# A change to a kernel

A Trainium2 kernel in Tile for eight cores. Each change is traced through the code before it is run; then its result is given, and at the end why.

## The inputs

From the reference program:

~~~python
kernel_name = 'mk_decoder_preln_d1_seqx_r4_75b89a'
~~~

The reference program's inputs, by name, type and shape, before any split over the cores:

~~~text
x: bfloat16 [4, 512, 512]
ctx_1024: bfloat16 [4, 512, 256]
L0_attn_Wq: bfloat16 [512, 2048]
L0_attn_Wk: bfloat16 [512, 128]
L0_attn_Wv: bfloat16 [512, 128]
L0_attn_Wo: bfloat16 [2048, 512]
L0_xattn_in_proj_w: bfloat16 [512, 256]
L0_xattn_conv_w: bfloat16 [512, 1, 4]
L0_xattn_conv_b: bfloat16 [512]
L0_xattn_x_proj_w: bfloat16 [48, 512]
L0_xattn_dt_proj_w: bfloat16 [512, 16]
L0_xattn_dt_proj_b: bfloat16 [512]
L0_xattn_A_log: bfloat16 [512, 16]
L0_xattn_D: bfloat16 [512]
L0_ffn_gate_w: bfloat16 [32, 512]
L0_ffn_gate_bias: bfloat16 [32]
L0_ffn_fc1_w: bfloat16 [256, 512]
L0_ffn_fc2_w: bfloat16 [512, 256]
L0_ffn_w1: bfloat16 [32, 256, 256]
L0_ffn_w2: bfloat16 [32, 256, 256]
L0_ffn_shared_up_w: bfloat16 [1024, 512]
L0_ffn_shared_down_w: bfloat16 [512, 1024]
~~~

## The kernel

This version passes the check below.

~~~python
from contextlib import ExitStack
import numpy as np
import ml_dtypes
import concourse.bass as bass
from concourse import mybir
from concourse.libnrt import get_dma_mask_from_physical, logical_to_physical_core_id
F32 = mybir.dt.float32
BF = mybir.dt.bfloat16
F16 = mybir.dt.float16
I32 = mybir.dt.int32
AF = mybir.ActivationFunctionType
ALU = mybir.AluOpType
PSUM = bass.MemoryType.PSUM
POOL = mybir.EngineType.Pool
PAIR = ("core_a", "core_b")
ALL = ("core_a", "core_b", "hbm")
SCALE = float(1.0 / np.sqrt(128.0))
def input_shard_spec():
    return {
        "x": (PAIR, None, None),
        "ctx_1024": (PAIR, None, None),
        "L0_ffn_w1": (ALL, None, None),
        "L0_ffn_w2": (ALL, None, None),
        "L0_ffn_shared_up_w": (ALL, None),
        "L0_ffn_shared_down_w": (None, ALL),
    }
def _route(arm, peer):
    src = arm.logical
    dst = src - src % 8 + peer
    ps = logical_to_physical_core_id(src)
    pd = logical_to_physical_core_id(dst)
    return pd % 8, arm.pa.rid, get_dma_mask_from_physical(ps, pd)
def _consts():
    eye = np.eye(128, dtype=np.float32)
    mk = np.zeros((2, 128, 2, 128), np.float32)
    mk[0, :, 0] = eye
    mk[1, :, 1] = eye
    ic = np.zeros((128, 160), np.float32)
    ic[:, 0:128] = eye
    for n in range(32):
        ic[16 + n, 128 + n] = 1
        ic[80 + n, 128 + n] = 1
    return mk, ic
def _sz(dt):
    return 4 if dt == F32 else 2
def kernel(tc, ins, outs):
    nc = tc.nc
    out = outs[0]
    x = ins["x"]
    ctx = ins["ctx_1024"]
    W = {k.split("_", 2)[2] if k.startswith("L0_") else k: v for k, v in ins.items()}
    bf = ml_dtypes.bfloat16
    mk_np, ic_np = _consts()
    hS = nc.sync.partition_id() % 2
    own = bass.ds(hS, 1)
    oth = bass.ds(1 - hS, 1)
    hV = nc.vector.partition_id() % 2
    ownV = bass.ds(hV, 1)
    with ExitStack() as st:
        P = st.enter_context(tc.tile_pool(name="P", bufs=1))
        PS = st.enter_context(tc.tile_pool(name="PS", bufs=1, space=PSUM))
        DR = st.enter_context(tc.tile_pool(name="DR", bufs=1, space=bass.MemoryType.DRAM))
        nm = [0]
        def T(shape, dt, name, off, bufs=1):
            return P.tile(shape, dt, name=name, tag=name, bufs=bufs, offset=off)
        class Region:
            def __init__(self, base, size):
                self.p, self.end = base, base + size
            def __call__(self, shape, dt, name, bufs=1):
                n = _sz(dt) * int(np.prod(shape[1:]))
                n = (n + 31) // 32 * 32
                off = self.p
                self.p += n * bufs
                assert self.p <= self.end, (name, self.p, self.end)
                if bufs > 1:
                    return lambda: T(shape, dt, name, off, bufs)
                return T(shape, dt, name, off)
        def ps(tag, bufs, shape=(128, 512), dt=F32):
            nm[0] += 1
            return PS.tile(list(shape), dt, name=f"{tag}{nm[0]}", tag=tag, bufs=bufs)
        K = 1024
        base = [0]
        def region(size):
            size = int(size)
            r = base[0]
            base[0] += size
            return r, size
        cst = region(106.75 * K)
        rW, rA, rE, rM, rD, rX = (region(k * K) for k in (16, 16, 27, 10, 24, 8))
        C = Region(*cst)
        every = C([128, 8, 5120], BF, "every")
        gpar = C([128, 2, 2, 128], F32, "gpar")
        xdr = C([112, 512], F32, "xdr")
        gath = nc.dram_tensor("gath", [2, 8, 128, 512], BF).ap()
        cc = st.enter_context(
            tc.collective(
                replica_groups=[list(range(8))],
                shared_outs=[every[:], gpar[:], xdr[:], gath],
                sems=6,
            )
        )
        s_w, s_x, s_g, s_o = cc.sems[0], cc.sems[1], cc.sems[2:4], cc.sems[4:6]
        def cnt(src, dst):
            return bin(get_dma_mask_from_physical(
                logical_to_physical_core_id(src), logical_to_physical_core_id(dst)
            )).count("1")
        def pair_send(dst, srcs, sem, lat):
            for arm in tc.SwitchCoreId([POOL], n=128):
                r = arm.logical % 8
                tp, rid, mask = _route(arm, r ^ 1)
                cc.remote_dma(
                    dst, srcs[r % 2], remote_sem=sem, pid=tp, routing_id=rid, dma_engine_mask=mask
                )
                cc.wait_inc(sem, cnt(arm.logical ^ 1, arm.logical), acquire=[dst], expected_ns=lat)
        A = Region(rD[0] + 4 * K, 28 * K)
        D = Region(*rD)
        xnT = D([128, 4, 512], F16, "xnT")
        inw = A([128, 2, 256], BF, "inw")
        ctx_sb = A([128, 4, 256], BF, "ctx_sb")
        idc = C([128, 160], BF, "idc")
        xs = C([128, 2, 2, 512], BF, "xs")
        cw = C([128, 2, 4], BF, "cw")
        cb = C([128, 2], BF, "cb")
        xpw = A([48, 2, 128], BF, "xpw")
        dtw = C([128, 2, 112], BF, "dtw")
        dtb = C([128, 2], BF, "dtb")
        dpar = C([128, 2], BF, "dpar")
        alog = C([128, 2, 16], BF, "alog")
        wk = A([128, 4, 128], BF, "wk")
        wv = A([128, 4, 128], BF, "wv")
        nc.vector.memset(dtw[:], 0.0)
        blocks = lambda k, pat: W[k].rearrange(pat, two=2, p=128)[own]
        nc.scalar.dma_start(out=ctx_sb[:], in_=ctx[0].rearrange("(b p) m -> p b m", p=128))
        nc.scalar.dma_start(out=idc[:], in_=nc.inline_tensor(ic_np.astype(bf), name="c_id")[:, :])
        nc.sync.dma_start(out=inw[:], in_=blocks("in_proj_w", "(j two p) d -> two p j d"))
        nc.sync.dma_start(out=cw[:], in_=blocks("conv_w", "(j two p) o t -> two p j (o t)"))
        xv = x[0].rearrange("(j two p) d -> p j two d", two=2, p=128)
        for j in range(2):
            nc.scalar.dma_start(out=xs[:, j], in_=xv[:, j])
        nc.sync.dma_start(out=xpw[:], in_=blocks("x_proj_w", "r (j two p) -> two r j p"))
        nc.sync.dma_start(out=alog[:], in_=blocks("A_log", "(j two p) n -> two p j n"))
        nc.sync.dma_start(out=cb[:], in_=blocks("conv_b", "(j two p) -> two p j"))
        nc.sync.dma_start(out=dtw[:, :, 0:16], in_=blocks("dt_proj_w", "(j two p) r -> two p j r"))
        nc.sync.dma_start(out=dtb[:], in_=blocks("dt_proj_b", "(j two p) -> two p j"))
        nc.sync.dma_start(out=dpar[:], in_=blocks("D", "(j two p) -> two p j"))
        nc.sync.dma_start(out=wk[:], in_=W["Wk"].rearrange("(k p) e -> p k e", p=128))
        nc.sync.dma_start(out=wv[:], in_=W["Wv"].rearrange("(k p) e -> p k e", p=128))
        w1n = T([128, 4, 2, 256], BF, "w1n", rA[0] + 8 * K)
        w2n = T([128, 4, 2, 256], BF, "w2n", rA[0] + 12 * K)
        upn = T([128, 4, 128], BF, "upn", rA[0] + 5 * K)
        dnn = T([128, 4, 128], BF, "dnn", rA[0] + 6 * K)
        xn = T([128, 4, 512], F16, "xn", rE[0] + 18 * K)
        gb = C([128, 32], BF, "gb")
        mk = C([128, 2, 128], F32, "mk")
        WQ = W["Wq"].rearrange("(k p) e -> p k e", p=128)
        def wload(name, slot, src):
            t = T([128, 4, 512], BF, name, slot)
            nc.sync.dma_start(out=t[:], in_=src)
            return t
        WO = W["Wo"].rearrange("(k p) e -> p k e", p=128)
        nc.sync.dma_start(out=w1n[:], in_=W["w1"].rearrange("e (a p) l -> p e a l", p=128))
        nc.sync.dma_start(out=w2n[:], in_=W["w2"].rearrange("e (a p) l -> p e a l", p=128))
        nc.sync.dma_start(out=upn[:], in_=W["shared_up_w"].rearrange("p (k d) -> p k d", k=4))
        nc.sync.dma_start(out=dnn[:], in_=W["shared_down_w"].rearrange("(k p) i -> p k i", p=128))
        wqs = [wload(f"wq{k}", rW[0] + 4 * K * k, WQ[:, :, 512 * k : 512 * (k + 1)]) for k in (0, 1)]
        nc.sync.dma_start(out=gb[:], in_=W["gate_bias"][:].unsqueeze(0).to_broadcast([128, 32]))
        nc.sync.dma_start(out=mk[:], in_=nc.inline_tensor(mk_np, name="c_mk")[own])
        fc1T = C([128, 4, 256], BF, "fc1T")
        fc2T = C([128, 2, 512], BF, "fc2T")
        gwT = C([128, 4, 32], BF, "gwT")
        xdp = T([112, 512], F32, "xdp", rW[0] + 8 * K)
        st.enter_context(tc.manual_schedule(engines={
            mybir.EngineType.PE, mybir.EngineType.Activation, mybir.EngineType.DVE, POOL,
            mybir.EngineType.SP,
        }))
        V = nc.vector
        warm = T([128, 512], BF, "warm", rE[0] + 25 * K)
        V.memset(warm[:], 0.0)
        idb = idc[:, 0:128]
        idh = C([128, 128], F16, "idh")
        idf = C([128, 128], F32, "idf")
        cbf = C([128, 2], F32, "cbf")
        cwf = C([128, 2, 4], F32, "cwf")
        mhalf = C([128, 1], F32, "mhalf")
        V.memset(mhalf[:], -0.5)
        ctxT = [A([128, 512], BF, f"ctxT{m}") for m in range(2)]
        inT = A([128, 2, 256], BF, "inT")
        u = C([128, 2, 512], F32, "u")
        xh = A([128, 2, 515], BF, "xh")
        xl = A([128, 2, 515], BF, "xl")
        uh = A([128, 2, 512], BF, "uh")
        ul = A([128, 2, 512], BF, "ul")
        xpT = A([128, 2, 112], BF, "xpT")
        xd32 = A([112, 512], F32, "xd32")
        diag = A([128, 8, 128], BF, "diag")
        va = C([128, 4, 129], F16, "va")
        nc.gpsimd.memset(xh[:, :, 0:3], 0.0)
        nc.gpsimd.memset(xl[:, :, 0:3], 0.0)
        nc.gpsimd.memset(xpT[:], 0.0)
        nc.gpsimd.memset(va[:, :, 128:129], 1.0)
        def pe_busy(n):
            t = ps("y", 1)
            for _ in range(n):
                nc.tensor.matmul(t[:], lhsT=warm[:, 0:128], rhs=warm[:], start=True, stop=True)
        pe_busy(8)
        for m in range(2):
            t = ps("m", 3, (128, 512), BF)
            for b in range(4):
                nc.tensor.transpose(
                    t[:, b * 128 : (b + 1) * 128], ctx_sb[:, b, m * 128 : (m + 1) * 128], idb
                )
            (V.tensor_copy if m else nc.scalar.copy)(ctxT[m][:], t[:])
        t = ps("m", 3, (128, 2, 256), BF)
        for m in range(2):
            for b in range(2):
                nc.tensor.transpose(
                    t[:, m, b * 128 : (b + 1) * 128], inw[:, b, m * 128 : (m + 1) * 128], idb
                )
        V.tensor_copy(inT[:], t[:])
        pe_busy(4)
        xin = []
        for e in range(2):
            p = ps("bc", 2)
            xin.append(p)
            for k in range(2):
                nc.tensor.matmul(
                    p[:], lhsT=inT[:, k, e * 128 : (e + 1) * 128], rhs=ctxT[k][:],
                    start=(k == 0), stop=(k == 1),
                )
        pe_busy(2)
        V.tensor_copy(cwf[:], cw[:])
        nc.scalar.copy(xh[:, 0, 3:515], xin[0][:])
        nc.scalar.copy(xh[:, 1, 3:515], xin[1][:])
        for k in range(4):
            V.tensor_scalar(diag[:, k, :], idb, cwf[:, 0, k : k + 1], None, ALU.mult)
        nc.gpsimd.tensor_tensor(
            diag[:, 4:8], idb.unsqueeze(1).to_broadcast([128, 4, 128]),
            cwf[:, 1].unsqueeze(2).to_broadcast([128, 4, 128]), ALU.mult,
        )
        nc.gpsimd.tensor_copy(idf[:], idb)
        for e in range(2):
            V.tensor_tensor(xl[:, e, 3:515], xin[e][:], xh[:, e, 3:515], ALU.subtract)
        aexp = C([128, 2, 16], F32, "aexp")
        nc.scalar.activation(aexp[:], alog[:], AF.Exp)
        V.tensor_copy(cbf[:], cb[:])
        tx = ps("m", 3, (128, 2, 64), BF)
        for e in range(2):
            nc.tensor.transpose(tx[:, e, 0:48], xpw[:, e, :], idb[0:48, 0:48])
        qs = [ps("S", 2), ps("S", 2)]
        for e in range(2):
            i = 0
            for s in (xh, xl):
                for k in range(4):
                    nc.tensor.matmul(
                        qs[e][:], lhsT=diag[:, e * 4 + k, :], rhs=s[:, e, k : k + 512],
                        start=(i == 0), stop=(i == 7),
                    )
                    i += 1
            nc.scalar.activation(u[:, e, :], qs[e][:], AF.Silu, bias=cbf[:, e : e + 1])
        V.tensor_copy(xpT[:, :, 0:48], tx[:, :, 0:48])
        V.tensor_copy(xpT[:, :, 64:112], tx[:, :, 0:48])
        V.tensor_copy(idh[:], idb)
        f_s6 = C([128, 6], F32, "s6", 4)
        f_mv = C([128, 2], F32, "mv", 4)
        f_rs = C([128, 1], F32, "rs", 4)
        def ln_stats(src):
            s6, mv, rs = f_s6(), f_mv(), f_rs()
            V.bn_stats(s6[:], src)
            V.bn_aggr(mv[:], s6[:])
            V.tensor_scalar(mv[:, 1:2], mv[:, 1:2], 1e-5, None, ALU.add)
            nc.gpsimd.tensor_tensor(rs[:], mv[:, 1:2], mhalf[:], ALU.pow)
            return mv, rs
        LX = [(f_s6(), f_mv(), f_rs()) for _ in range(4)]
        for b in range(2):
            V.bn_stats(LX[b][0][:], xs[:, 0, b, :])
        dtT = C([112, 2, 128], BF, "dtT")
        for e in range(2):
            V.tensor_copy(uh[:, e, :], u[:, e, :])
            V.tensor_tensor(ul[:, e, :], u[:, e, :], uh[:, e, :], ALU.subtract)
            if e == 0:
                V.bn_stats(LX[2][0][:], xs[:, 1, 0, :])
        p = ps("m", 3)
        for e in range(2):
            for k, s in enumerate((uh, ul)):
                nc.tensor.matmul(
                    p[0:112, :], lhsT=xpT[:, e, :], rhs=s[:, e, :],
                    start=(e == 0 and k == 0), stop=(e == 1 and k == 1),
                )
        nc.scalar.copy(xdp[:], p[0:112, :])
        for arm in tc.SwitchCoreId([POOL], n=128):
            r = arm.logical % 8
            tp, rid, mask = _route(arm, r ^ 1)
            cc.remote_dma(xdr[:], xdp[:], remote_sem=s_x, pid=tp, routing_id=rid, dma_engine_mask=mask)
        V.bn_stats(LX[3][0][:], xs[:, 1, 1, :])
        V.tensor_copy(dtw[:, :, 64:80], dtw[:, :, 0:16])
        for s6, mv, rs in LX:
            V.bn_aggr(mv[:], s6[:])
        for s6, mv, rs in LX:
            V.tensor_scalar(mv[:, 1:2], mv[:, 1:2], 1e-5, None, ALU.add)
            nc.gpsimd.tensor_tensor(rs[:], mv[:, 1:2], mhalf[:], ALU.pow)
        mine = T([128, 5120], BF, "mine", rM[0])
        def ex_t(e):
            t = ps("m", 3, (128, 1024), BF)
            if e < 4:
                for kl in range(2):
                    for a in range(2):
                        for h, w in ((0, w1n), (512, w2n)):
                            nc.tensor.transpose(
                                t[:, h + kl * 256 + a * 128 : h + kl * 256 + (a + 1) * 128],
                                w[:, e, a, kl * 128 : (kl + 1) * 128], idb,
                            )
            else:
                for k in range(4):
                    nc.tensor.transpose(t[:, k * 128 : (k + 1) * 128], upn[:, k, :], idb)
                    nc.tensor.transpose(t[:, 512 + k * 128 : 512 + (k + 1) * 128], dnn[:, k, :], idb)
            return lambda eng: eng(mine[:, e * 1024 : (e + 1) * 1024], t[:])
        for e in (0, 1):
            ex_t(e)(nc.scalar.copy)
        t = ps("m", 3, (128, 2, 128), BF)
        for j in range(2):
            nc.tensor.transpose(t[0:112, j, :], dtw[:, j, :], idb)
        pe_busy(9)
        for arm in tc.SwitchCoreId([POOL], n=128):
            cc.wait_inc(s_x, cnt(arm.logical ^ 1, arm.logical), acquire=[xdr[:]], expected_ns=5000)
        for b in range(4):
            _, mv, rs = LX[b]
            V.tensor_scalar(
                xn[:, b, :], xs[:, b // 2, b % 2, :], mv[:, 0:1], rs[:], ALU.subtract, ALU.mult
            )
        V.tensor_copy(dtT[:], t[0:112, :, :])
        aneg = C([128, 2, 16], F32, "aneg")
        V.tensor_scalar(aneg[:], aexp[:], -1.0, None, ALU.mult)
        dtbf = C([128, 2], F32, "dtbf")
        V.tensor_copy(dtbf[:], dtb[:])
        dpf = C([128, 2], F32, "dpf")
        V.tensor_copy(dpf[:], dpar[:])
        for b in range(4):
            t = ps("m", 3, (128, 4, 128), F16)
            for k in range(4):
                nc.tensor.transpose(t[:, k, :], xn[:, b, k * 128 : (k + 1) * 128], idh[:])
            (V.tensor_copy if b % 2 else nc.scalar.copy)(xnT[:, :, b * 128 : (b + 1) * 128], t[:])
        kT = C([128, 512], F16, "kT")
        pk = ps("m", 3)
        for k in range(4):
            nc.tensor.matmul(pk[:], lhsT=wk[:, k, :], rhs=xnT[:, k, :], start=(k == 0), stop=(k == 3))
        pe_busy(6)
        xd = C([112, 512], BF, "xd")
        dt = T([128, 2, 512], F32, "dt", rX[0])
        dtu = T([128, 2, 512], F32, "dtu", rX[0] + 4 * K)
        E2 = Region(*rE)
        f_da = E2([128, 2, 256], F32, "da", 4)
        f_ss = E2([128, 2, 256], F32, "ss", 7)
        f_bs = E2([128, 1, 256], F32, "bs", 3)
        f_yt = lambda: T([128, 2, 256], F32, "yt", rE[0] + 8 * K + 14 * K + 3 * K)
        carry = C([128, 16, 2], F32, "carry")
        U = [dict() for _ in range(32)]
        y = [None, None]
        def lsl(i):
            c = i // 16
            return slice(c * 256, (c + 1) * 256)
        def sc_bc(i):
            u_ = [(0, i), (1, i - 2)]
            u_ = [(k, m) for k, m in u_ if 0 <= m < 32]
            bc = ps("bc", 2, (128, 2, 256))
            for k, m in u_:
                col = 128 + 16 * k + m % 16
                nc.tensor.matmul(
                    bc[:, k, :], lhsT=idc[0:112, col : col + 1].to_broadcast([112, 128]),
                    rhs=xd[:, lsl(m)], start=True, stop=True,
                )
            if i < 32:
                bs = f_bs()
                nc.scalar.copy(bs[:, 0, :], bc[:, 0, :])
                U[i]["bs"] = bs
            if i >= 2:
                U[i - 2]["c"] = bc
        def sc_da(i):
            da = f_da()
            U[i]["da"] = da
            for j in range(2):
                nc.scalar.activation(
                    da[:, j, :], dt[:, j, lsl(i)], AF.Exp, scale=aneg[:, j, i % 16 : i % 16 + 1]
                )
        def sc_db(i):
            ss = f_ss()
            U[i]["s"] = ss
            nc.gpsimd.tensor_tensor(
                ss[:], dtu[:, :, lsl(i)], U[i]["bs"][:].to_broadcast([128, 2, 256]), ALU.mult
            )
        f_pT = D([128, 4, 512], F16, "pT", 2)
        f_qT = D([128, 2, 256], F16, "qT", 2)
        f_o16 = D([128, 2, 2, 128], F16, "o16", 2)
        rcs = C([128, 32], F32, "rcs")
        rbad = C([128, 32], BF, "rbad")
        rbig = C([128, 32], BF, "rbig")
        nbf = C([1, 1], F32, "nbf")
        nbad = C([1, 1], I32, "nbad")
        mx = C([128, 1], F32, "mx")
        oTt = D([128, 16, 256], F16, "oT")
        H = [dict() for _ in range(8)]
        def at_q(hp, a):
            d = H[hp]
            wq = wqs[hp // 2]
            if a == 0:
                d["qp"] = ps("m", 3)
            p = d["qp"]
            for k in range(4):
                c = (hp % 2) * 256 + a * 128
                nc.tensor.matmul(
                    p[:, a * 256 : (a + 1) * 256], lhsT=wq[:, k, c : c + 128],
                    rhs=xqT[:, k, :, :], start=(k == 0), stop=(k == 3),
                )
            if a == 1:
                d["q"] = f_qT()
                nc.scalar.copy(d["q"][:], p[:].rearrange("p (a q) -> p a q", a=2))
        def at_s(hp, t4):
            d = H[hp]
            if t4 == 0:
                d["p"] = f_pT()
            s = ps("S", 2)
            nc.tensor.matmul(
                s[:], lhsT=kT[:, t4 * 128 : (t4 + 1) * 128], rhs=d["q"][:], start=True, stop=True
            )
            nc.scalar.activation(d["p"][:, t4, :], s[:], AF.Exp, scale=SCALE)
        def at_av(hp):
            d = H[hp]
            d["av"] = []
            for qb in range(2):
                av = ps("m", 3, (128, 2, 129))
                for a in range(2):
                    for t4 in range(4):
                        c = a * 256 + qb * 128
                        nc.tensor.matmul(
                            av[:, a, :], lhsT=d["p"][:, t4, c : c + 128], rhs=va[:, t4, :],
                            start=(t4 == 0), stop=(t4 == 3),
                        )
                d["av"].append(av)
        def at_norm(hp):
            d = H[hp]
            d["o"] = f_o16()
            for qb in range(2):
                rc = rcs[:, 4 * hp + 2 * qb : 4 * hp + 2 * qb + 2].unsqueeze(2)
                av = d["av"][qb]
                nc.vector.reciprocal(rc, av[:, :, 128:129])
                nc.vector.tensor_tensor(
                    d["o"][:, qb, :, :], av[:, :, 0:128], rc.to_broadcast([128, 2, 128]), ALU.mult
                )
        def at_t(hp):
            d = H[hp]
            t = ps("m", 3, (128, 4, 128), F16)
            for a in range(2):
                for qb in range(2):
                    nc.tensor.transpose(t[:, a * 2 + qb, :], d["o"][:, qb, a, :], idh[:])
            nc.scalar.copy(
                oTt[:, 2 * hp : 2 * hp + 2, :].rearrange("p a q -> p (a q)"),
                t[:].rearrange("p a q -> p (a q)"),
            )
        def sc_scan(i, j):
            ss, da = U[i]["s"], U[i]["da"]
            nc.vector.tensor_tensor_scan(
                ss[:, j, :], da[:, j, :], ss[:, j, :],
                0.0 if i < 16 else carry[:, i % 16, j : j + 1], ALU.mult, ALU.add,
            )
        def sc_carry(i):
            if i < 16:
                nc.gpsimd.tensor_copy(carry[:, i, :], U[i]["s"][:, :, 255])
        def sc_mul(i):
            ss = U[i]["s"]
            nc.vector.tensor_tensor(
                ss[:], ss[:], U[i]["c"][:, 1:2, :].to_broadcast([128, 2, 256]), ALU.mult
            )
        def sc_add(i):
            if i % (4 if i < 16 else 2):
                nc.gpsimd.tensor_tensor(U[i]["s"][:], U[i - 1]["s"][:], U[i]["s"][:], ALU.add)
        def sc_sum(i):
            w = 4 if i < 16 else 2
            if i % w == w - 1:
                n = i % 16
                if n == w - 1:
                    y[i // 16] = ps("y", 1, (128, 2, 256))
                nc.tensor.matmul(
                    y[i // 16][:], lhsT=idf[:], rhs=U[i]["s"][:], start=(n == w - 1), stop=(n == 15)
                )
        def step(i, extras, small=()):
            def few(k):
                for op in small[k] if small else ():
                    op()
            if i + 2 < 34:
                sc_bc(i + 2)
            if i + 2 < 32:
                sc_da(i + 2)
            if 0 <= i - 1 < 32:
                sc_carry(i - 1)
            if i + 1 < 32:
                sc_db(i + 1)
            if i < 32:
                sc_scan(i, 0)
            few(0)
            if i < 32:
                sc_scan(i, 1)
            few(1)
            if 0 <= i - 2 < 32:
                sc_add(i - 2)
            if 0 <= i - 1 < 32:
                sc_mul(i - 1)
            few(2)
            for f in extras:
                f()
            if 0 <= i - 3 < 32:
                sc_sum(i - 3)
        V.tensor_tensor(xd32[:], xdp[:], xdr[:], ALU.add)
        V.tensor_copy(xd[:], xd32[:])
        V.tensor_tensor(xd[64:112, :], xd32[64:112, :], xd[64:112, :], ALU.subtract)
        pdt = []
        for j in range(2):
            p = ps("m", 3)
            pdt.append(p)
            nc.tensor.matmul(p[:], lhsT=dtT[:, j, :], rhs=xd[:], start=True, stop=True)
        xqT = C([128, 4, 2, 128], F16, "xqT")
        for j in range(2):
            V.tensor_copy(
                xqT[:, :, j : j + 1, :],
                xnT[:].rearrange("p k (j two q) -> p k j two q", j=2, two=2)[:, :, j, ownV, :],
            )
        V.tensor_copy(kT[:], pk[:])
        nc.scalar.activation(dt[:, 0, :], pdt[0][:], AF.Softplus, bias=dtbf[:, 0:1])
        V.tensor_tensor(dtu[:, 0, :], dt[:, 0, :], u[:, 0, :], ALU.mult)
        sc_bc(0)
        nc.scalar.activation(dt[:, 1, :], pdt[1][:], AF.Softplus, bias=dtbf[:, 1:2])
        V.tensor_tensor(dtu[:, 1, :], dt[:, 1, :], u[:, 1, :], ALU.mult)
        sc_da(0)
        sc_bc(1)
        sc_db(0)
        sc_da(1)
        at_q(0, 0)
        at_q(0, 1)
        p = ps("m", 3)
        for b in range(4):
            for k in range(4):
                nc.tensor.matmul(
                    p[:, b * 128 : (b + 1) * 128], lhsT=xnT[:, k, b * 128 : (b + 1) * 128],
                    rhs=wv[:, k, :], start=(k == 0), stop=(k == 3),
                )
        nc.scalar.copy(va[:, :, 0:128], p[:].rearrange("p (b e) -> p b e", b=4))
        at_q(1, 0)
        at_q(1, 1)
        for k in (2, 3):
            wqs.append(wload(f"wq{k}", rW[0] + 4 * K * k, WQ[:, :, 512 * k : 512 * (k + 1)]))
        fc1n = T([128, 2, 512], BF, "fc1n", rA[0])
        fc2n = T([128, 4, 256], BF, "fc2n", rA[0] + 2 * K)
        gwn = T([32, 512], BF, "gwn", rA[0] + 4 * K)
        nc.sync.dma_start(out=fc1n[:], in_=W["fc1_w"].rearrange("(a p) d -> p a d", p=128))
        nc.sync.dma_start(out=fc2n[:], in_=W["fc2_w"].rearrange("(a p) d -> p a d", p=128))
        nc.sync.dma_start(out=gwn[:], in_=W["gate_w"][:, :])
        wos = [None] * 4
        def wo_load(k):
            wos[k] = wload(f"wo{k}", (rW if k < 2 else rA)[0] + 4 * K * k, WO[:, 4 * k : 4 * k + 4, :])
        A2 = Region(*rA)
        x1 = A2([128, 2, 512], F32, "x1")
        z = A2([128, 2, 512], F32, "z")
        x2 = A2([128, 2, 512], F32, "x2")
        f_nb = C([128, 1], F32, "nb", 2)
        OP = [None, None]
        def oproj(qb, lo, hi):
            if lo == 0:
                OP[qb] = ps("m", 3)
            for k in range(lo, hi):
                nc.tensor.matmul(
                    OP[qb][:], lhsT=oTt[:, k, qb * 128 : (qb + 1) * 128], rhs=wos[k // 4][:, k % 4, :],
                    start=(k == 0), stop=(k == 15),
                )
        LS = [None, None]
        def x1_a(qb):
            nc.vector.tensor_tensor(
                x1[:, qb : qb + 1, :], OP[qb][:].unsqueeze(1), xs[:, qb, ownV, :], ALU.add
            )
        def at_flag():
            nc.vector.tensor_scalar(rbig[:], rcs[:], 1.0, None, ALU.is_gt)
            nc.vector.scalar_tensor_tensor(rbad[:], rcs[:], 2.0**-25, rbig[:], ALU.is_lt, ALU.max)
            p = ps("m", 3, (128, 32))
            nc.tensor.matmul(p[0:1, :], lhsT=va[:, 0, 128:129], rhs=rbad[:], start=True, stop=True)
            nc.vector.tensor_reduce(nbf[:], p[0:1, :], mybir.AxisListType.X, ALU.add)
            nc.vector.tensor_copy(nbad[:], nbf[:])
        def at_safe():
            for hp in range(8):
                d = H[hp]
                wq = T([128, 4, 256], BF, f"wqr{hp}", rD[0])
                nc.scalar.dma_start(out=wq[:], in_=WQ[:, :, 256 * hp : 256 * (hp + 1)])
                qp = ps("m", 3)
                for a in range(2):
                    for k in range(4):
                        nc.tensor.matmul(
                            qp[:, a * 256 : (a + 1) * 256], lhsT=wq[:, k, a * 128 : (a + 1) * 128],
                            rhs=xqT[:, k, :, :], start=(k == 0), stop=(k == 3),
                        )
                d["q"] = f_qT()
                nc.scalar.copy(d["q"][:], qp[:].rearrange("p (a q) -> p a q", a=2))
                d["p"] = f_pT()
                for a in range(2):
                    for qb in range(2):
                        s = ps("S", 2)
                        nc.tensor.matmul(
                            s[:], lhsT=d["q"][:, a, qb * 128 : (qb + 1) * 128], rhs=kT[:],
                            start=True, stop=True,
                        )
                        nc.vector.tensor_reduce(mx[:], s[:], mybir.AxisListType.X, ALU.max)
                        nc.vector.tensor_scalar(mx[:], mx[:], -SCALE, None, ALU.mult)
                        pe = T([128, 512], F16, f"pe{hp}{a}{qb}", rD[0] + 2 * K)
                        nc.scalar.activation(pe[:], s[:], AF.Exp, bias=mx[:], scale=SCALE)
                        t = ps("m", 3, (128, 4, 128), F16)
                        for t4 in range(4):
                            nc.tensor.transpose(t[:, t4, :], pe[:, t4 * 128 : (t4 + 1) * 128], idh[:])
                        c = a * 256 + qb * 128
                        nc.vector.tensor_copy(d["p"][:, :, c : c + 128], t[:])
                at_av(hp)
                at_norm(hp)
                at_t(hp)
            for qb in range(2):
                oproj(qb, 0, 16)
                x1_a(qb)
        def at_check():
            bad = nc.values_load(
                nbad[0:1, 0:1], engines=[mybir.EngineType.PE, mybir.EngineType.Activation, mybir.EngineType.DVE, mybir.EngineType.SP],
                min_val=0, max_val=4096,
            )
            with tc.If(bad > 0):
                at_safe()
        def x1_s(qb):
            LS[qb] = ln_stats(x1[:, qb, :])
        def x1_b(qb):
            mv, rs = LS[qb]
            nb = f_nb()
            nc.vector.tensor_scalar(nb[:], mv[:, 0:1], rs[:], -1.0, ALU.mult, ALU.mult)
            nc.scalar.activation(z[:, qb, :], x1[:, qb, :], AF.Silu, bias=nb[:], scale=rs[:])
        f_g = A2([128, 2, 2, 128], F32, "g", 2)
        YT = [None, None]
        def fin_a(c):
            L = slice(c * 256, (c + 1) * 256)
            YT[c] = yt = f_yt()
            for j in range(2):
                nc.vector.scalar_tensor_tensor(
                    yt[:, j, :], u[:, j, L], dpf[:, j : j + 1], y[c][:, j, :], ALU.mult, ALU.add
                )
        def fin_b(c):
            L = slice(c * 256, (c + 1) * 256)
            G[c] = g = f_g()
            yt = YT[c]
            for j in range(2):
                nc.vector.tensor_tensor(
                    g[:, :, j, :], yt[:, j, :].rearrange("p (r l) -> p r l", r=2),
                    z[:, j, L].rearrange("p (r l) -> p r l", r=2), ALU.mult,
                )
            pair_send(gpar[:, c], (g[:, 1], g[:, 0]), s_g[c], 4000)
        D2 = Region(*rD)
        f_nf = D2([128, 512], F32, "nf", 1)
        f_nh = D2([128, 512], BF, "nh", 1)
        f_nl = D2([128, 512], BF, "nl", 1)
        f_nxT = D2([128, 4, 128], BF, "nxT", 2)
        f_nlT = D2([128, 4, 128], BF, "nlT", 2)
        f_hs = D2([128, 8, 128], BF, "hs", 2)
        f_rl = D2([128, 2, 2, 128], BF, "rl", 5)
        f_rw = D2([128, 2, 2, 128], BF, "rw", 2)
        f_xl = D2([128, 2, 128], BF, "xlT", 2)
        f_yl = D2([128, 2, 128], BF, "ylT", 2)
        f_ob = D2([128, 512], BF, "ob", 2)
        f_cwT = D2([32, 128], BF, "cwT", 2)
        GS = {k: C([128, n], F32, "g_" + k) for k, n in
              (("ex", 32), ("sc", 32), ("sb", 32), ("m8", 32), ("gs", 8), ("g8", 8), ("pen", 4),
               ("t8", 8), ("ws", 32), ("sum", 1))}
        f_cwb = C([128, 32], BF, "cwb", 2)
        N = [dict(), dict()]
        def h_x2p(j, g):
            p = N[j]["xp"] = ps("m", 3)
            for c in range(4):
                jj, hh = c // 2, c % 2
                pc = p[:, c * 128 : (c + 1) * 128]
                nc.tensor.matmul(pc, lhsT=g[:, hh, jj, :], rhs=mk[:, hh, :], start=True, stop=False)
                nc.tensor.matmul(pc, lhsT=gpar[:, j, jj, :], rhs=mk[:, 1 - hh, :], start=False, stop=True)
        def h_x2v(j):
            nc.vector.tensor_tensor(x2[:, j, :], x1[:, j, :], N[j]["xp"][:], ALU.add)
            N[j]["ln"] = ln_stats(x2[:, j, :])
        def h_nf(j):
            mv, rs = N[j]["ln"]
            nf, nh = f_nf, f_nh
            nc.vector.tensor_scalar(nf[:], x2[:, j, :], mv[:, 0:1], rs[:], ALU.subtract, ALU.mult)
            nc.scalar.copy(nh[:], nf[:])
        def h_nl(j):
            nc.vector.tensor_tensor(f_nl[:], f_nf[:], f_nh[:], ALU.subtract)
        def h_t(j, which):
            s = (f_nh, f_nl)[which]
            d = (f_nxT, f_nlT)[which]()
            N[j]["nx" if which == 0 else "nl"] = d
            t = ps("m", 3, (128, 4, 128), BF)
            for k in range(4):
                nc.tensor.transpose(t[:, k, :], s[:, k * 128 : (k + 1) * 128], idb)
            nc.scalar.copy(d[:], t[:])
        def h_gate(j):
            lg = ps("m", 3, (128, 32))
            i = 0
            for s in (N[j]["nx"], N[j]["nl"]):
                for k in range(4):
                    nc.tensor.matmul(
                        lg[:], lhsT=s[:, k, :], rhs=gwT[:, k, :], start=(i == 0), stop=(i == 7)
                    )
                    i += 1
            ex = N[j]["ex"] = GS["ex"]
            nc.scalar.activation(ex[:], lg[:], AF.Exp, scale=-1.0)
        def h_route(j):
            ex = GS["ex"]
            sc, sb, m8, gs, g8, pen, t8, wsl_, sm = (GS[k] for k in
                ("sc", "sb", "m8", "gs", "g8", "pen", "t8", "ws", "sum"))
            cwb = N[j]["cwb"] = f_cwb()
            m83 = m8[:].rearrange("p (a b) -> p a b", a=4)
            sb3 = sb[:].rearrange("p (a b) -> p a b", a=4)
            V = nc.vector
            ops = [
                lambda: V.tensor_scalar(ex[:], ex[:], 1.0, None, ALU.add),
                lambda: V.reciprocal(sc[:], ex[:]),
                lambda: V.tensor_tensor(sb[:], sc[:], gb[:], ALU.add),
            ] + [
                lambda q=q: V.max(out=m8[:, 8 * q : 8 * q + 8], in_=sb[:, 8 * q : 8 * q + 8]) for q in range(4)
            ] + [
                lambda: V.memset(gs[:, 4:8], -1e30),
                lambda: V.tensor_tensor(gs[:, 0:4], m83[:, :, 0], m83[:, :, 1], ALU.add),
                lambda: V.max(out=g8[:], in_=gs[:]),
                lambda: V.tensor_scalar(pen[:], gs[:, 0:4], g8[:, 1:2], -1e30, ALU.is_lt, ALU.mult),
                lambda: V.tensor_tensor(sb3, sb3, pen[:].unsqueeze(2).to_broadcast([128, 4, 8]), ALU.add),
                lambda: V.max(out=t8[:], in_=sb[:]),
                lambda: V.scalar_tensor_tensor(wsl_[:], sb[:], t8[:, 7:8], sc[:], ALU.is_ge, ALU.mult),
                lambda: V.tensor_reduce(sm[:], wsl_[:], mybir.AxisListType.X, ALU.add),
                lambda: V.reciprocal(sm[:], sm[:]),
                lambda: V.tensor_scalar(cwb[:], wsl_[:], sm[:], 2.5, ALU.mult, ALU.mult),
            ]
            return ops
        def h_cw(j):
            cwb = N[j]["cwb"]
            t = ps("m", 3, (128, 128), BF)
            nc.tensor.transpose(t[0:32, :], cwb[:], idb)
            cwT = N[j]["cwT"] = f_cwT()
            nc.vector.tensor_copy(cwT[:], t[0:32, :])
            N[j]["cw"] = T([128, 32, 1, 128], BF, f"cwbc{j}", rE[0] if j else rM[0])
        def h_cwb(j, g):
            p = ps("bc", 2, (128, 4, 128)) if j else ps("m", 3, (128, 4, 128))
            for q in range(4):
                nc.tensor.matmul(
                    p[:, q, :], lhsT=idb[0:32, 4 * g + q : 4 * g + q + 1].to_broadcast([32, 128]),
                    rhs=N[j]["cwT"][:], start=True, stop=True,
                )
            nc.scalar.copy(N[j]["cw"][:, 4 * g : 4 * g + 4, 0, :], p[:])
        def l_lat(j):
            xlT = N[j]["xl"] = f_xl()
            nxT = N[j]["nx"]
            p = ps("m", 3, (128, 2, 128))
            for a in range(2):
                for k in range(4):
                    nc.tensor.matmul(
                        p[:, a, :], lhsT=fc1T[:, k, a * 128 : (a + 1) * 128], rhs=nxT[:, k, :],
                        start=(k == 0), stop=(k == 3),
                    )
            nc.scalar.copy(xlT[:], p[:])
        def l_up(j, i):
            nxT = N[j]["nx"]
            if i == 0:
                N[j]["hs"] = f_hs()
            p = ps("S", 2, (128, 4, 128))
            for a in range(4):
                for k in range(4):
                    nc.tensor.matmul(
                        p[:, a, :], lhsT=every[:, i + a, 4096 + k * 128 : 4096 + (k + 1) * 128],
                        rhs=nxT[:, k, :], start=(k == 0), stop=(k == 3),
                    )
            nc.scalar.activation(N[j]["hs"][:, i : i + 4, :], p[:], AF.Relu)
        def l_sq(j, i):
            r3 = N[j]["hs"][:, i : i + 4, :]
            nc.vector.tensor_tensor(r3, r3, r3, ALU.mult)
        def l_down(j):
            acc = N[j]["acc"] = ps("m", 3)
            for i in range(8):
                nc.tensor.matmul(
                    acc[:], lhsT=N[j]["hs"][:, i, :], rhs=every[:, i, 4608:5120], start=(i == 0), stop=False
                )
        def e_up(j, ep, sq):
            p = ps("S", 2, (128, 2, 2, 128))
            w = every[:, ep // 2]
            xlT = N[j]["xl"]
            for e2 in range(2):
                o = ((2 * ep + e2) % 4) * 1024
                for a in range(2):
                    for k in range(2):
                        nc.tensor.matmul(
                            p[:, e2, a, :], lhsT=w[:, o + k * 256 + a * 128 : o + k * 256 + (a + 1) * 128],
                            rhs=xlT[:, k, :], start=(k == 0), stop=(k == 1),
                        )
            rl = N[j][ep] = f_rl()
            nc.scalar.activation(rl[:], p[:], AF.Relu)
            if sq is not None:
                nc.scalar.activation(rl[:], rl[:], AF.Square)
        def e_mul(j, ep, sq):
            rl = N[j][ep]
            c = N[j]["cw"][:, 2 * ep : 2 * ep + 2].to_broadcast([128, 2, 2, 128])
            if sq is None:
                rw = f_rw()
                nc.vector.tensor_tensor(rw[:], rl[:], c, ALU.mult)
                nc.vector.tensor_tensor(rl[:], rw[:], rl[:], ALU.mult)
            else:
                nc.vector.tensor_tensor(rl[:], rl[:], c, ALU.mult)
        def e_down(j, ep):
            w = every[:, ep // 2]
            hT = N[j][ep]
            if ep == 0:
                N[j]["yl"] = ps("m", 3, (128, 2, 128))
            yl = N[j]["yl"]
            for e2 in range(2):
                o = ((2 * ep + e2) % 4) * 1024 + 512
                for b in range(2):
                    for a in range(2):
                        nc.tensor.matmul(
                            yl[:, b, :], lhsT=w[:, o + a * 256 + b * 128 : o + a * 256 + (b + 1) * 128],
                            rhs=hT[:, e2, a, :], start=(ep == 0 and e2 == 0 and a == 0 and b == 0),
                            stop=(ep == 15 and e2 == 1 and a == 1), skip_group_check=True,
                        )
        ov = out.rearrange("b (j two p) d -> j b two p d", two=2, p=128)
        def tail(j):
            acc, yl = N[j]["acc"], N[j]["yl"]
            ylT, ob = f_yl(), f_ob()
            nc.scalar.copy(ylT[:], yl[:])
            for b in range(2):
                nc.tensor.matmul(
                    acc[:], lhsT=ylT[:, b, :], rhs=fc2T[:, b, :], start=False, stop=(b == 1)
                )
            nc.vector.tensor_tensor(ob[:], acc[:], x2[:, j, :], ALU.add)
            for arm in tc.SwitchCoreId([POOL, mybir.EngineType.SP], n=128):
                r = arm.logical % 8
                if r == 0:
                    cc.wait_inc(s_o[j], sum(cnt(arm.logical + q, arm.logical) for q in range(1, 8)), acquire=[gath])
                    nc.sync.dma_start(out=ov[j, 0, 0], in_=ob[:])
                    for q in range(1, 8):
                        nc.sync.dma_start(out=ov[j, q // 2, q % 2], in_=gath[j, q])
                else:
                    tp, rid, mask = _route(arm, 0)
                    cc.remote_dma(
                        gath[j, r], ob[:], remote_sem=s_o[j], pid=tp, routing_id=rid, dma_engine_mask=mask
                    )
        def fc_t(which):
            if which == 0:
                t = ps("m", 3, (128, 4, 256), BF)
                for k in range(4):
                    for a in range(2):
                        nc.tensor.transpose(
                            t[:, k, a * 128 : (a + 1) * 128], fc1n[:, a, k * 128 : (k + 1) * 128], idb
                        )
                nc.vector.tensor_copy(fc1T[:], t[:])
            elif which == 1:
                t = ps("m", 3, (128, 2, 512), BF)
                for k in range(2):
                    for a in range(4):
                        nc.tensor.transpose(
                            t[:, k, a * 128 : (a + 1) * 128], fc2n[:, a, k * 128 : (k + 1) * 128], idb
                        )
                nc.vector.tensor_copy(fc2T[:], t[:])
            else:
                t = ps("m", 3, (128, 4, 32), BF)
                for k in range(4):
                    nc.tensor.transpose(t[:, k, :], gwn[:, k * 128 : (k + 1) * 128], idb[0:32, 0:32])
                nc.scalar.copy(gwT[:], t[:])
        inc = []
        def gather_weights():
            inc.append(cc.remote_dma_broadcast_einops(
                every[:], mine[:], remote_sem=s_w, repeat="R p f -> S p R f"
            ))
        G = [None, None]
        X = {i: [] for i in range(40)}
        FN = {i: [[], [], []] for i in range(40)}
        def fine(i, k, f, *a):
            FN[i][k].append(lambda: f(*a))
        def add(i, f, *a):
            X[i].append(lambda: f(*a))
        for i in range(14):
            hp = 1 + i // 2
            if i % 2 == 0:
                add(i, at_s, hp, 0)
                add(i, at_s, hp, 1)
                if hp >= 2:
                    add(i, at_t, hp - 2)
                if hp < 7:
                    if hp == 1:
                        add(i, at_q, hp + 1, 0)
                    add(i, at_q, hp + 1, 1)
            else:
                add(i, at_s, hp, 2)
                add(i, at_s, hp, 3)
                add(i, at_av, hp - 1)
                if hp < 6:
                    add(i, at_q, hp + 2, 0)
                add(i, at_norm, hp - 1)
        b = 14
        add(b, at_t, 6)
        add(b, at_av, 7)
        add(b, at_norm, 7)
        add(b + 1, oproj, 0, 0, 8)
        add(b + 1, at_t, 7)
        add(b + 1, at_flag)
        add(b + 2, oproj, 0, 8, 16)
        add(b + 3, oproj, 1, 0, 8)
        fine(b + 3, 1, x1_a, 0)
        add(b + 4, oproj, 1, 8, 16)
        fine(b + 5, 1, x1_a, 1)
        fine(b + 5, 2, at_check)
        add(b + 5, x1_s, 0)
        add(b + 5, x1_s, 1)
        add(b + 5, fin_a, 0)
        add(b + 6, x1_b, 0)
        add(b + 6, x1_b, 1)
        EX = {}
        for k in range(3):
            add(9 + 2 * k, fc_t, k)
            e = 2 + k
            add(1 + 2 * k, lambda e=e: EX.update({e: ex_t(e)}))
            fine(2 + 2 * k, 2, lambda e=e: EX[e](nc.vector.tensor_copy))
        add(7, gather_weights)
        add(2, wo_load, 0)
        for k in (1, 2, 3):
            add(7, wo_load, k)
        F = b + 7
        add(F, fin_b, 0)
        add(F + 2, lambda: h_x2p(0, G[0]))
        fine(F + 3, 0, h_x2v, 0)
        fine(F + 4, 0, h_nf, 0)
        fine(F + 4, 2, h_nl, 0)
        add(F + 4, h_t, 0, 0)
        add(F + 4, h_t, 0, 1)
        add(F + 5, lambda: cc.wait_inc(s_w, inc[0], acquire=[every[:]]))
        add(F + 5, h_gate, 0)
        add(F + 5, l_lat, 0)
        for k, op in enumerate(h_route(0)):
            fine(F + 6 + k // 9, k % 9 // 3, op)
        add(F + 6, l_up, 0, 0)
        add(F + 7, h_cw, 0)
        add(F + 7, l_up, 0, 4)
        fine(F + 8, 2, l_sq, 0, 0)
        fine(F + 8, 2, l_sq, 0, 4)
        add(F + 8, h_cwb, 0, 0)
        add(F + 8, h_cwb, 0, 1)
        add(F + 9, l_down, 0)
        ne = [0]
        LA = 3
        def moe(j, sq=None):
            ep = ne[0]
            if ep < 16:
                e_up(j, ep, sq)
            if ep % 2 == 0 and ep < 12:
                h_cwb(j, ep // 2 + 2)
            if 1 <= ep <= 16:
                e_mul(j, ep - 1, sq)
            if LA <= ep < 16 + LA:
                e_down(j, ep - LA)
            ne[0] += 1
        for i in range(F + 8, 35):
            add(i, moe, 0, 1)
        at_s(0, 0)
        at_s(0, 1)
        for f in (lambda: at_s(0, 3), lambda: at_s(0, 2)):
            X[0].insert(0, f)
        for i in range(35):
            step(i, X[i], FN[i])
        fin_a(1)
        fin_b(1)
        def M(n=1):
            for _ in range(n):
                if ne[0] < 16 + LA:
                    moe(0, 1)
                    if ne[0] == 16 + LA:
                        tail(0)
        def R(lo, hi):
            for op in RT[lo:hi]:
                op()
        M(5)
        h_x2p(1, G[1])
        h_x2v(1)
        h_nf(1)
        h_nl(1)
        M(3)
        h_t(1, 0)
        h_t(1, 1)
        M()
        RT = h_route(1)
        h_gate(1)
        l_lat(1)
        l_up(1, 0)
        R(0, 6)
        M()
        R(6, 12)
        l_up(1, 4)
        M()
        R(12, 18)
        M()
        h_cw(1)
        h_cwb(1, 0)
        h_cwb(1, 1)
        l_sq(1, 0)
        l_sq(1, 4)
        M(20)
        l_down(1)
        ne[0] = 0
        for ep in range(16 + LA):
            moe(1)
        tail(1)
~~~

## The check

Each version is built for the chip and then run in the instruction-level simulator with its race detector on. The run must end, and the outputs must be finite and agree with the reference within bounds. A version can fail by a data race, a semaphore race, a deadlock, NaN or inf, wrong values, a read of memory that it has not written, or a refusal by the build. The simulator fills memory that was never written with NaN and refuses most reads of bytes that still belong to an earlier tile. Tile gives a tile its slot at its first write; tiles of one tag take their slots in the order in which the code first writes them, while other ready work may be reordered; a deadlock over slots is found when the kernel is built.

## Change 1, to the kernel above

~~~diff
--- before.py
+++ after.py
@@ -669,13 +669,23 @@
                ("t8", 8), ("ws", 32), ("sum", 1))}
         f_cwb = C([128, 32], BF, "cwb", 2)
         N = [dict(), dict()]
-        def h_x2p(j, g):
-            p = N[j]["xp"] = ps("m", 3)
+        def h_x2p(j, g, part):
+            if part == 0:
+                N[j]["xp"] = ps("bc", 2) if j else ps("m", 3)
+            p = N[j]["xp"]
             for c in range(4):
                 jj, hh = c // 2, c % 2
                 pc = p[:, c * 128 : (c + 1) * 128]
-                nc.tensor.matmul(pc, lhsT=g[:, hh, jj, :], rhs=mk[:, hh, :], start=True, stop=False)
-                nc.tensor.matmul(pc, lhsT=gpar[:, j, jj, :], rhs=mk[:, 1 - hh, :], start=False, stop=True)
+                if part == 0:
+                    nc.tensor.matmul(
+                        pc, lhsT=g[:, hh, jj, :], rhs=mk[:, hh, :], start=(c == 0), stop=False,
+                        skip_group_check=True,
+                    )
+                else:
+                    nc.tensor.matmul(
+                        pc, lhsT=gpar[:, j, jj, :], rhs=mk[:, 1 - hh, :], start=False, stop=True,
+                        skip_group_check=True,
+                    )
         def h_x2v(j):
             nc.vector.tensor_tensor(x2[:, j, :], x1[:, j, :], N[j]["xp"][:], ALU.add)
             N[j]["ln"] = ln_stats(x2[:, j, :])
@@ -879,17 +889,17 @@
             hp = 1 + i // 2
             if i % 2 == 0:
                 add(i, at_s, hp, 0)
-                add(i, at_s, hp, 1)
                 if hp >= 2:
                     add(i, at_t, hp - 2)
                 if hp < 7:
                     if hp == 1:
                         add(i, at_q, hp + 1, 0)
                     add(i, at_q, hp + 1, 1)
+                add(i, at_s, hp, 1)
             else:
                 add(i, at_s, hp, 2)
+                add(i, at_av, hp - 1)
                 add(i, at_s, hp, 3)
-                add(i, at_av, hp - 1)
                 if hp < 6:
                     add(i, at_q, hp + 2, 0)
                 add(i, at_norm, hp - 1)
@@ -923,7 +933,8 @@
             add(7, wo_load, k)
         F = b + 7
         add(F, fin_b, 0)
-        add(F + 2, lambda: h_x2p(0, G[0]))
+        add(F + 1, lambda: h_x2p(0, G[0], 0))
+        add(F + 2, lambda: h_x2p(0, G[0], 1))
         fine(F + 3, 0, h_x2v, 0)
         fine(F + 4, 0, h_nf, 0)
         fine(F + 4, 2, h_nl, 0)
@@ -948,7 +959,11 @@
             ep = ne[0]
             if ep < 16:
                 e_up(j, ep, sq)
-            if ep % 2 == 0 and ep < 12:
+            if j == 1 and ep == 1:
+                h_cw(1)
+                for g in range(3):
+                    h_cwb(1, g)
+            if ep % 2 == 0 and (2 if j else 0) <= ep < 12:
                 h_cwb(j, ep // 2 + 2)
             if 1 <= ep <= 16:
                 e_mul(j, ep - 1, sq)
@@ -974,30 +989,29 @@
         def R(lo, hi):
             for op in RT[lo:hi]:
                 op()
+        RT = h_route(1)
+        h_x2p(1, G[1], 0)
         M(5)
-        h_x2p(1, G[1])
+        h_x2p(1, G[1], 1)
+        M()
         h_x2v(1)
+        M(2)
         h_nf(1)
         h_nl(1)
-        M(3)
+        M()
         h_t(1, 0)
         h_t(1, 1)
         M()
-        RT = h_route(1)
         h_gate(1)
         l_lat(1)
         l_up(1, 0)
         R(0, 6)
         M()
+        l_up(1, 4)
         R(6, 12)
-        l_up(1, 4)
+        l_sq(1, 0)
         M()
         R(12, 18)
-        M()
-        h_cw(1)
-        h_cwb(1, 0)
-        h_cwb(1, 1)
-        l_sq(1, 0)
         l_sq(1, 4)
         M(20)
         l_down(1)
~~~

### Trace

1. The hunks, in order.
 - `h_x2p(j, g, part)`: splits the pair sum into an own half (part 0) and a peer half (part 1). The PSUM tile moves to tag `bc` for j=1. `start` is now set only at c=0 of part 0.
 - Attention extras, even steps: `at_s(hp, 1)` moves behind `at_t` and `at_q`. Odd steps: `at_av(hp - 1)` moves ahead of `at_s(hp, 3)`. Tags `S`, `m`, `pT`, `qT`.
 - Part 0 for j=0 is added at F+1 and part 1 at F+2.
 - `moe`: for j=1, `h_cw(1)` and `h_cwb(1, 0..2)` run at ep 1, and the later `h_cwb` calls start at ep 2.
 - Epilogue: `RT = h_route(1)` moves up, `h_x2p(1)` is split around `M(5)`, the `M` calls are redistributed, and `l_up`/`l_sq` move.

2. Does one `start` serve four column blocks? The tile is [128, 512] F32, 2 KiB per partition, one bank. The Trainium skill's PSUM page states that the first-flag matmul clears the written bits over the whole bank on the quadrants it writes, and that a matmul without the flag overwrites where the bit is clear. c=0 clears everything and writes columns 0-127. c=1 meets clear bits on 128-255 and overwrites, and so do c=2 and c=3. Each block covers 128 partitions, so no quadrant is half set. Part 1 (c=0..3, `start=False`) meets set bits and adds. If an fp32 matmul runs in several passes, the first overwrites and the others add. The sum is `g*mk[hh] + gpar*mk[1-hh]`, as before.

3. Can another group clear those bits between the parts? The skill limits the clear to the bank of the output. Banks: y 1 + m 3 + bc 2 + S 2 = 8, and each live tile holds a whole bank. Only `xp` is written in its bank until `h_x2v` reads it. `skip_group_check=True` stands on both calls, so the check of interleaved groups is waived for them.

4. Operand arrival. j=0: `fin_b(0)` runs in X[21] and sets `G[0]`; the lambdas at 22 and 23 read it when called. Part 0 reads only `g`, written by DVE, and `mk`, loaded at the start. Part 1 reads `gpar[:, 0]`, which `cc.wait_inc(..., acquire=[dst])` in `pair_send` covers; that call precedes both parts. j=1: `fin_b(1)` precedes both calls. The concurrent reader of `g` is the remote DMA, so both only read. No semaphore count alters.

5. Slots under manual order, where each engine follows the code: a stall for ever would need a tile whose release stands later in the code than an allocation needing its slot. `m` for j=0: `xp` is live from 22 to `h_x2v` at 24 (fine slot 0). The `OP` tiles are released by `x1_a` at 17 and 19. Steps 22 and 23 allocate no other `m`, so one of three is in use. `h_t` at 25 follows.

6. `bc` for j=1: the last scan tiles are `sc_bc(32)` at i=30 and `sc_bc(33)` at i=31, read by `sc_mul(30)` at i=31 and `sc_mul(31)` at i=32. `xp` is allocated after the loop, so both are released by earlier code. During `M(5)`, `h_cwb(0, ...)` takes `m`, since j=0. `h_x2v(1)` precedes the first `h_cwb(1)`, which then has both slots.

7. Count of `moe(0)`. The loop runs i=29..34, leaving `ne` at 6. `M(5)` gives 11, `M()` 12, `M(2)` 14, `M()` 15, `M()` 16, then 17 and 18 around the route pieces, and `M(20)` executes ep 18 and calls `tail(0)` once. While `acc` and `yl` of j=0 are live, one `m` slot remains. At ep 6, 8 and 10 `h_cwb(0)` takes and frees it. `h_t(1, 0)`, `h_t(1, 1)`, `h_gate` and `l_lat` each take it and release it by an ACT read before the next. `h_x2p(1)` no longer uses it.

8. Does `e_mul` read `cw` of j=1 before it is written? In the second phase `ne[0] = 0`. ep 0: `e_up` only; the test `(2 if j else 0) <= ep` excludes 0. ep 1: `h_cw(1)` makes `cwT` and the `cw` tile, groups 0, 1, 2 fill entries 0-11, then `e_mul(1, 0)` reads 0-1. ep 2: group 3 (12-15). ep 10: group 7 (28-31). `e_mul(1, 15)` at ep 16 reads 30-31. All eight groups are written once, each before its reader. For j=0 the bound is 0, so groups 2-7 stay as they were.

9. `h_cw(1)` takes one `m` while `acc` of j=1 holds another; `yl` comes at ep 3, after the DVE copy frees the first. The `cw` tile is 32*128*2 = 8192 bytes at `rE[0]`, over the `da` slots (4*2048), last read by `sc_scan(31, 1)` in the loop. No clash.

10. Is `h_route(1)` safe before `h_gate(1)`? It builds closures over `GS["ex"]`, a fixed tile, and names the `cwb` tile, which gets its slot only at the write. It lists 3+4+10 = 17 operations; `R(0,6)`, `R(6,12)`, `R(12,18)` run all of them, after `h_gate(1)` writes `ex`. `h_cw(1)` reads `cwb` later still.

11. `hs`: `l_up(1, 0)` creates the tile, `l_up(1, 4)` fills the second half, then `l_sq(1, 0)`, `l_sq(1, 4)`, and `l_down(1)` after `M(20)`. Each half is squared once, after its Relu. `nf`/`nh`/`nl`: `h_nf(1)` follows `h_x2v(1)`, and the transposes follow `h_nl(1)` with only an `M()` between. `ln_stats` tiles have four slots.

12. Attention order. Step 0: `at_s(0,2)`, `at_s(0,3)`, `at_s(1,0)`, `at_q(2,0)`, `at_q(2,1)`, `at_s(1,1)`. Does `q(2)` overwrite what `at_s(1,1)` needs? Two `qT` slots: `q(2)` takes that of `q(0)`, whose last reader, `at_s(0,3)`, stands before. A middle even step, i=6 (hp 4): `q(5)` takes the slot of `q(3)`, last read at step 5, while `q(4)` stays. Step 12 (hp 7) has no `at_q`.

13. Odd step i=5 (hp 3): `at_av(2)` reads `p(2)`, completed at step 3; `at_s(3, 3)` writes `p(3)` in the other slot. The `m` order remains av, av, qp, then `at_norm` frees both av before the `ex_t` tile. `S` tiles are read by ACT in the same order as PE writes them. At i=13, `at_av(6)` and `at_s(7, 3)` follow suit; `at_av(7)` stands in step 14. No cycle.

14. Weighing: no fault was found in slots, indices or order. The riskiest new access is part 1 accumulating onto blocks c=1..3 that never had their own `start`; the c=0 start clears the whole bank before them and nothing else writes that bank. The forecast is a pass.

Verdict before the run: it passes the check (chance of passing: 90 in 100).

### Result

The version passed the check.

## Why change 1 passed

A near version deadlocked:

~~~text
concourse.bass_interp.DeadlockException: Deadlock detected!
Tile m256_3319 (needed by I-3320, InstMatmult from kernel.py::755) is waiting for a slot of tag 'm' of pool 'PS' (bufs=3); all of that tag's slots are held by m244_2916, m250_2978, m254_3302.
If the tiles on a line above must be live at the same time, raise bufs= for their tag or give some of them another tag.
Core 0, ins I-3321, InstMatmult from kernel.py::755 deadlocked waiting for instruction I-3320, InstMatmult from kernel.py::755 to start in instruction I-3321
Core 0, ins I-3322, InstMatmult from kernel.py::755 deadlocked waiting for instruction I-3320, InstMatmult from kernel.py::755 to start in instruction I-3322
[cut]
~~~

From that version to this one:

~~~diff
--- before.py
+++ after.py
@@ -672,5 +672,5 @@
         def h_x2p(j, g, part):
             if part == 0:
-                N[j]["xp"] = ps("m", 3)
+                N[j]["xp"] = ps("bc", 2) if j else ps("m", 3)
             p = N[j]["xp"]
             for c in range(4):
~~~

The place that could most easily have broken is the earlier allocation of the pair sum for j=1. The epilogue now calls `h_x2p(1, G[1], 0)` before `M(5)`, and only `h_x2v(1)`, after `M(5)` and one further `M()`, releases the tile. Tag `m` has three slots. When the loop ends (`ne` = 6), two are held by `acc` and `yl` of j=0, which `tail(0)` frees much later.

In the near version `xp` took the third slot. Counting `ps` calls identifies the message's tiles: m244 is `acc`, m250 `yl`, m254 `xp`; 255 is the `S` tile of `e_up` at ep 6, and m256 is the tile of `h_cwb(0, 5)`, whose matmul I-3320 waits. A slot comes free after `h_x2v(1)` at the earliest; that reads what the part 1 matmuls write, and those stand behind I-3320 in the order of PE, so the cycle closes.

`ps("bc", 2) if j else ps("m", 3)` removes it. After the loop both `bc` tiles have had their last readers, `sc_mul(30)` at i=31 and `sc_mul(31)` at i=32, so `xp` gets a slot and `m` keeps one free for `h_cwb(0, ...)`. The deciding rule, in the message and the code: a tag's tile waits until one of its `bufs` slots is released.

The split accumulation holds too: per the Trainium skill's PSUM page, the c=0 start clears the whole bank's written bits.

The trace in hindsight. Steps 6 and 7 decided it: both `bc` tiles are released before `xp` is allocated, and with `acc` and `yl` live "one `m` slot remains", which `h_cwb(0)` takes at ep 6, 8 and 10. Step 7 notes that "`h_x2p(1)` no longer uses it" without following what would happen if it did; the near version's deadlock supplies that. Step 14 ranked the unstarted blocks c=1..3 as riskiest; the near failure lay in the tag instead. The pass shows that the sums came out right in the simulator; whether an fp32 matmul runs in several passes, the conditional of step 2, it does not show, and the chip was not run.

To carry over. When a PSUM tile is allocated earlier under a manual order, count the tag's live tiles over its whole longer life, and check that no allocation of that tag before its releasing reader needs the slot it holds.
